# A change to a kernel

A Trainium2 kernel in raw Bass. Each change is traced through the code before it is run; then its result is given, and at the end why.

## The inputs

From the reference program:

~~~python
kernel_name = 'mk_early_fusion_d1_tok_img768_r4_32d4cd'
~~~

The reference program's inputs, by name, type and shape:

~~~text
x: float32 [8, 3, 64, 64]
txt: float32 [8, 128, 192]
L0_tok_W0: float32 [64, 48]
L0_tok_b0: float32 [64]
L0_tok_W1: float32 [64, 192]
L0_tok_b1: float32 [64]
L0_tok_W2: float32 [64, 768]
L0_tok_b2: float32 [64]
L0_tok_Wf: float32 [192, 192]
L0_tok_bf: float32 [192]
L0_tok_idx0: int32 [4096]
L0_tok_idx1: int32 [1024]
L0_tok_idx2: int32 [256]
L0_attn_w_qkv: float32 [12, 3, 192, 64]
L0_attn_w_o: float32 [768, 192]
L0_ffn_Wr: float32 [8, 192]
L0_ffn_Wi: float32 [8, 768, 192]
L0_ffn_bi: float32 [8, 768]
L0_ffn_Wo: float32 [8, 192, 768]
L0_ffn_bo: float32 [8, 192]
~~~

## The kernel

This version passes the check below. Parts that the changes do not touch are left out, as marked.

~~~python
from contextlib import ExitStack
import numpy as np
import concourse.bass as bass
from concourse import mybir
F32 = mybir.dt.float32
F32R = mybir.dt.float32r
I32 = mybir.dt.int32
U32 = mybir.dt.uint32
ALU = mybir.AluOpType
ACT = mybir.ActivationFunctionType
AX_X = mybir.AxisListType.X
# ... lines 12 to 17 stand in the diff
D = 192
KH = D // 2
MT = SEQ // P
NT = B * MT
NTOK = NT * P
HEADS, DH = 12, 64
NPAIR = HEADS // 2
DI = HEADS * DH
EMB = 64
E = 8
# ... lines 28 to 30 left out
REGION = NTOK + P
NBLK = 2 * NT + E
NBLK_LOADED = NBLK + 4
SPARE = NBLK_LOADED - 2 * NT
SLOTS = E * REGION + SPARE * P
ROW = D + 2
EPS = 1e-5
PRIMED = 1
class FillCount:
    def __init__(self, engine, free=None):
        self.engine, self.free = engine, free
        self.n, self.step_start, self.before, self.batch_first = [0, 0], [0, 0], None, None
    def enter_loop(self):
        self.before, self.n = self.n, [0, 0]
    def leave_loop(self):
        self.n = [self.before[j] + (B - 1) * self.n[j] for j in range(2)]
        self.before = None
    def count(self, j, b, n, per_batch):
        return n if self.before is None else (b - 1) * per_batch[j] + self.before[j] + n
    def done(self, j, b):
        return self.count(j, b, self.n[j], self.per_batch)
    def next(self, j, b):
        self.engine.wait_ge(self.free[j], self.done(j, b) + PRIMED)
        self.n[j] += 1
        return j
    def settled(self, b):
        for j in range(2):
            self.engine.wait_ge(self.free[j], self.done(j, b) + PRIMED)
    def settled_before_step(self, b):
        for j in range(2):
            self.engine.wait_ge(self.free[j], self.count(j, b, self.step_start[j], self.per_batch) + PRIMED)
    per_batch = (14, 13)
# ... lines 63 to 70 stand in the diff
    def sem(name):
        return ctx.enter_context(nc.semaphore(name))
    with ctx:
        h = sb(ctx, "h", [P, NT + MT, D])
        wi = sb(ctx, "wi", [KH + 1, 2, E * F])
        ident = sb(ctx, "ident", [P, P])
        tri = sb(ctx, "tri", [P, P])
        ones = sb(ctx, "ones", [P, P])
        wr = sb(ctx, "wr", [KH, 2, E])
        epsc = sb(ctx, "epsc", [P, 1])
        stats = sb(ctx, "stats", [P, NT + MT, 6])
        mv = sb(ctx, "mv", [P, NT + MT, 2])
        rstd = sb(ctx, "rstd", [P, NT + MT])
# ... lines 84 to 106 stand in the diff
        ya = sb(tk, "ya", [P, B * TOK_IMG])
        yb = sb(tk, "yb", [EMB, B * TOK_IMG])
        a1 = sb(tk, "a1", [64, TOK_IMG])
        a2 = sb(tk, "a2", [P, B, TOK_IMG])
        w0 = sb(tk, "w0", [48, EMB])
        w1 = sb(tk, "w1", [96, 2, EMB])
        w2 = sb(tk, "w2", [96, 8, EMB])
        wfa = sb(tk, "wfa", [P, D])
        wfb = sb(tk, "wfb", [EMB, D])
        bca = sb(tk, "bca", [P, 1])
# ... lines 117 to 128 stand in the diff
        pT = sb(at, "pT", [P, MT, SEQ])
# ... lines 130 to 162 stand in the diff
        bo_bc = sb(mo, "bo_bc", [P, E * D])
        xr = [sb(mo, f"xr{u}", [P, ROW]) for u in range(2)]
        dst = [sb(mo, f"dst{u}", [P, 2]) for u in range(2)]
        dst_next = [sb(mo, f"dst_next{u}", [P, 2]) for u in range(2)]
        xT = [sb(mo, f"xT{u}", [KH + 1, 2, P]) for u in range(2)]
        hs = sb(mo, "hs", [P, F])
        hT = sb(mo, "hT", [P, FT, P])
# ... lines 170 to 181 stand in the diff
        a_xn = sem("batch_normalised")
        x_full = [sem("projection0_ready"), sem("projection1_ready")]
        x_hi = [sem("projection0_high_part_ready"), sem("projection1_high_part_ready")]
        w_split, w_high = sem("attention_weights_split"), sem("attention_weights_high_parts")
        x_free = [sem("projection0_copied"), sem("projection1_copied")]
        s_full, s_max, exp_done = sem("scores_ready"), sem("max_ready"), [sem(f"exp_done{m}") for m in range(MT)]
        r_ready, p_ready, p_free = sem("sum_inverted"), sem("probs_ready"), [sem("probs0_used"), sem("probs1_used")]
        t_full, t_free = sem("probs_transposed"), [sem("transpose0_copied"), sem("transpose1_copied")]
        o_full, o_free = sem("head_pair_ready"), sem("head_pair_copied")
        h_done = sem("attention_added")
        r_ln, r_copy, r_gap, r_exp, r_masks, r_slot, r_free, r_end, r_blk = map(sem, (
            "router_input_ready", "routed_rows_copied", "logit_gap_ready", "gap_exp_ready", "choice_masks_ready",
            "slots_ready", "routed_rows_free", "pad_slots_ready", "block_experts_ready"))
        r_chain = sem("router_dve_step")
        s_scat, s_pads = sem("rows_scattered"), sem("padding_scattered")
        s_rconst, s_rpad = sem("router_constants_loaded"), sem("padding_rows_loaded")
        b_load = [sem("block_loaded0"), sem("block_loaded1")]
        b_x, b_xev, b_h, b_g, b_t, b_tev, b_y, b_yev, b_yw = map(sem, (
            "block_transposed", "block_transpose_copied", "hidden_ready", "gelu_done", "hidden_transposed",
            "hidden_transpose_copied", "expert_out_ready", "expert_bias_added", "expert_out_weighted"))
        b_addr, b_dst = sem("next_addresses_copied"), sem("addresses_ready")
        y_free = [sem("result0_free"), sem("result1_free")]
        b_scat = [sem("result_scattered0"), sem("result_scattered1")]
        z_load = [sem("results_loaded0"), sem("results_loaded1")]
        z_chain, z_sum, z_out = sem("first_result_added"), sem("output_tile_ready"), sem("output_stored")
        primed = [*x_free, *exp_done, *p_free, *t_free, o_free, r_free, b_xev, b_tev, b_yev, *y_free]
        block = ctx.enter_context(nc.Block())
        h_flat = h[:].rearrange("p t d -> p (t d)")
        def staged(kt, part):
            if kt == 0:
                return oT[0:KH, 2 * part:2 * part + 2, :].rearrange("p a b -> p (a b)")
# ... lines 213 to 223 stand in the diff
                sp.dma_start(dst_[:], src).then_inc(s_tokw, 16)
            sp.dma_start(wfa[:], WfT[0:P, :]).then_inc(s_tokw, 16)
            sp.dma_start(wfb[:], WfT[P:D, :]).then_inc(s_tokw, 16)
            sp.dma_start(bca[0:EMB, :], b0).then_inc(s_tokw, 16)
# ... lines 228 to 250 stand in the diff
            def first_slot(n):
                return sp.value_load(brow[0:1, bass.ds(n, 1)], min_val=0, max_val=SLOTS - P)
            for u in range(2):
                sp.dma_start(xr[u][:], xg[bass.ds(first_slot(u), P), :]).then_inc(b_load[u], 16)
            with sp.Fori(0, NBLK // 2) as i:
                for u in range(2):
# ... lines 257 to 259 left out
                    sp.dma_start(xr[u][:], xg[bass.ds(slot, P), :]).then_inc(b_load[u], 16)
# ... lines 261 to 264 left out
            for b in range(B):
# ... lines 266 to 268 left out
                for c in range(2):
                    src = z[c * NTOK + b * SEQ:c * NTOK + (b + 1) * SEQ, :].rearrange("(m p) d -> p m d", p=P)
                    sp.dma_start(zc[c][b % 2][:], src).then_inc(z_load[b % 2], 16)
# ... lines 272 to 277 left out
        @block.gpsimd
        def _(pool):
            for s in primed:
                pool.sem_inc(s, PRIMED)
# ... lines 282 to 299 stand in the diff
                    pool.memset(kz[i][0][s][DH:P, :].bitcast(F32), 0.0).then_inc(s_setup, 1)
                    pool.memset(kz[i][1][s][0:DH, :].bitcast(F32), 0.0).then_inc(s_setup, 1)
            def scatter_rows(r):
                pool.wait_ge(r_copy, r + 1)
                pool.wait_ge(r_slot, r + 1)
                pool.nop(nofuse=True)
                for c in range(2):
                    for m in range(MT):
                        pool.indirect_dma_start(out=xg, out_offset=bass.IndirectOffsetOnAxis(ap=sloti[:, c, m:m + 1], axis=0),
                                                in_=rows[c][:, m, :], in_offset=None).then_inc(s_scat, 16)
                pool.wait_ge(s_scat, 16 * 2 * MT * (r + 1) if isinstance(r, int) else r * (16 * 2 * MT) + 16 * 2 * MT)
                pool.sem_inc(r_free, 1)
# ... lines 312 to 322 stand in the diff
            with pool.Fori(0, NBLK // 2) as i:
                for u in range(2):
                    pool.wait_ge(b_yw, 2 * i + u + 1)
                    pool.nop(nofuse=True)
                    pool.indirect_dma_start(out=z, out_offset=bass.IndirectOffsetOnAxis(ap=dst[u][:, 0:1].bitcast(I32), axis=0),
                                            in_=yv[u][:], in_offset=None).then_inc(b_scat[u], 16)
                    pool.wait_ge(b_scat[u], 16 * (i + 1))
                    pool.sem_inc(y_free[u], 1)
# ... lines 331 to 383 stand in the diff
                last.then_inc(t_pe, 1)
                k += 1
            for b in range(0, B, 2):
                start_product(k)
                for j in range(2):
                    last = pe.matmul(bank[k % 4][0:EMB, j * TOK_IMG:(j + 1) * TOK_IMG],
# ... lines 390 to 399 stand in the diff
                    k += 1
            PB = [bank[0], bank[1]]
# ... lines 402 to 408 stand in the diff
            fills = FillCount(pe, x_free)
            def split_product(o, lhsT, rhs, kts):
                steps_ = [(kt, a, c) for kt in range(kts) for a, c in PARTS]
                for i, (kt, a, c) in enumerate(steps_):
                    last = pe.matmul(o, lhsT(kt, a), rhs(kt, c), start=i == 0, stop=i == len(steps_) - 1)
                return last
            def transpose_tokens(b, nth):
                pe.wait_ge(a_xn, nth + 1)
                for kt in range(2):
                    o = PB[fills.next(kt, b)]
                    for m in range(MT):
                        last = pe.transpose(o[0:KH, m * P:(m + 1) * P], xnb[:, m, kt * KH:(kt + 1) * KH], ident[:])
                    last.then_inc(x_full[kt], 1)
            def values(b, m, j):
                o = PB[fills.next(j, b)]
                c0 = 2 * DI + j * 384
                split_product(o[:, 0:384], lambda kt, a: xb[a][:, kt, m * P:(m + 1) * P],
                              lambda kt, c: wq[c][:, kt, c0:c0 + 384], 2).then_inc(x_full[j], 1)
# ... lines 427 to 455 left out
            def route_rank(b, r):
# ... lines 457 to 459 left out
                pe.matmul(o[:, E * MT:2 * E * MT], ones[:], msum[:], start=True, stop=True).then_inc(x_full[1], 1)
# ... lines 461 to 494 left out
            def batch(b, route):
                for n in range(HEADS):
# ... lines 497 to 506 left out
                    if n % 2 == 0:
                        pe.wait_ge(o_free, b * NPAIR + p + PRIMED)
# ... lines 509 to 522 left out
                pe.wait_ge(o_free, b * NPAIR + NPAIR + PRIMED)
# ... lines 524 to 555 left out
            pe.wait_ge(s_moew, 64)
            pe.wait_ge(s_setup, 13)
# ... lines 558 to 561 left out
            with pe.Fori(0, NBLK // 2) as i:
                ex = [expert_of_block(2 * i + u) for u in range(3)]
                for u in range(2):
                    n = 2 * i + u
                    for f in range(2):
                        pe.wait_ge(b_g, 2 * n + f + 1)
                        pe.wait_ge(b_tev, 2 * n + PRIMED)
                        for j in range(3):
                            last = pe.transpose(TT[f][:, j * P:(j + 1) * P], hs[:, (3 * f + j) * P:(3 * f + j + 1) * P], ident[:])
# ... lines 571 to 574 left out
                    for j in range(FT):
                        if j % 3 == 0:
                            pe.wait_ge(b_tev, 2 * n + j // 3 + 1 + PRIMED)
                        last = pe.matmul(YB[u][:, 0:D], hT[:, j, :], wo2[:, bass.ds(ex[u] * FT + j, 1), :].rearrange("p o d -> p (o d)"),
# ... lines 579 to 581 left out
        def _(act):
            def tok_copy(k, out_, in_, bias=None):
                act.wait_ge(t_pe, k + 1)
                act.wait_ge(t_ev, k)
                if bias is None:
# ... lines 587 to 624 stand in the diff
                seen.n[j] += 1
            def tokens(b):
                for kt in range(2):
                    full(kt, b)
                    act.activation(xb[0][:, kt, :], bank[kt][0:KH, 0:SEQ], ACT.Copy).then_inc(x_hi[kt], 1)
            def values(b, m, j):
                if j == 0:
                    full(0, b)
                    act.activation(v[:, m, 0:384], bank[0][:, 0:384], ACT.Copy).then_inc(x_free[0], 1)
                else:
                    seen.n[1] += 1
            def projected(b, p, j):
                full(j, b)
                if j == 0:
                    act.activation(qT[p % 2][0][:], bank[0][:, 0:SEQ], ACT.Copy, scale=DH ** -0.5).then_inc(x_hi[0], 1)
                else:
                    act.activation(kz[p % 2][0][0][0:DH, :], bank[1][0:DH, 0:SEQ], ACT.Copy)
                    act.activation(kz[p % 2][1][0][DH:P, :], bank[1][DH:P, 0:SEQ], ACT.Copy).then_inc(x_hi[1], 1)
            def logits_copied(b):
                full(0, b)
                act.activation(logits[:].rearrange("p t e -> p (t e)"), bank[0][:, 0:MT * E], ACT.Copy).then_inc(x_free[0], 1)
            def ranks_copied(b):
                full(1, b)
                act.activation(rank[:].rearrange("p a n -> p (a n)"), bank[1][:, 0:2 * E * MT], ACT.Copy).then_inc(x_free[1], 1)
            def route_transposed(b, kt):
                full(kt, b)
                act.activation(xt[:, kt, :], bank[kt][0:KH, 0:SEQ], ACT.Copy).then_inc(x_free[kt], 1)
# ... lines 652 to 685 left out
            def copy_rows(r):
                act.wait_ge(r_ln, r + 1)
                act.activation(rows[1][:, :, 0:D], rows[0][:, :, 0:D], ACT.Copy).then_inc(r_copy, 1)
            def gap_exp(r):
                act.wait_ge(r_gap, r + 1)
                act.activation(wts[:, 1, :], wts[:, 0, :], ACT.Exp).then_inc(r_exp, 1)
            def batch(b, route):
                for n in range(HEADS):
                    act.wait_ge(p_free[(n + 1) % 2], b * (HEADS // 2) + (n + 1) // 2 + PRIMED)
                    for j in range(2):
                        e = n * MT + j
                        act.wait_ge(t_full, b * HEADS * MT + e + 1)
                        act.activation(pT[:, j, :], bank[5 + e % 2][:, 0:SEQ], ACT.Copy).then_inc(t_free[e % 2], 1)
# ... lines 699 to 725 left out
            with act.Fori(0, NBLK // 2) as i:
                for u in range(2):
                    for f in range(2):
                        act.wait_ge(b_h, 4 * i + 2 * u + f + 3)
# ... lines 730 to 769 stand in the diff
                dve.wait_ge(x_hi[j], highs.done(j, b) + 1)
                highs.n[j] += 1
                seen.n[j] += 1
            def full(j, b):
                dve.wait_ge(x_full[j], seen.done(j, b) + 1)
                seen.n[j] += 1
            def normalised(nth):
                for m in range(MT):
                    t = nth * MT + m
                    last = dve.tensor_scalar(xnb[:, m, :], h_flat[:, bass.ds(t * D, D)], mv[:, bass.ds(t, 1), 0:1].rearrange("p o d -> p (o d)"),
                                             rstd[:, bass.ds(t, 1)], ALU.subtract, ALU.mult)
                last.then_inc(a_xn, 1)
            def tokens(b):
                for kt in range(2):
                    high(kt, b)
                    dve.tensor_tensor(xb[1][:, kt, :], bank[kt][0:KH, 0:SEQ], xb[0][:, kt, :].bitcast(F32), ALU.subtract).then_inc(x_free[kt], 1)
# ... lines 786 to 802 left out
            def step(instruction, r, last=False):
                steps[0] += 1
                instruction.then_inc(r_chain, 1)
                dve.wait_ge(r_chain, r * STEPS + steps[0])
            v_, y, q = (rs[:, i, :] for i in range(3))
            def route_norm(b, r):
                steps[0] = 0
                for j in range(2):
                    dve.wait_ge(x_free[j], seen.done(j, b) + PRIMED)
# ... lines 812 to 837 left out
            def route_choose(b, r):
                seen.n[0] += 1
                dve.wait_ge(x_free[0], seen.done(0, b) + PRIMED)
# ... lines 841 to 848 left out
            def route_masks(r):
                dve.tensor_tensor(wts[:, 0, :], mx8[:, :, 1], mx8[:, :, 0], ALU.subtract).then_inc(r_gap, 1)
# ... lines 851 to 856 left out
                dve.tensor_tensor(msum[:], m01[:, 0].rearrange("p e t -> p (e t)"), m01[:, 1].rearrange("p e t -> p (e t)"), ALU.add).then_inc(r_masks, 1)
# ... lines 858 to 865 left out
            def route_slots(b, r):
                seen.n[1] += 1
                dve.wait_ge(x_free[1], seen.done(1, b) + PRIMED)
# ... lines 869 to 881 left out
                dve.tensor_copy(sloti[:], slotf[:]).then_inc(r_slot, 1)
# ... lines 883 to 915 left out
            def row_max(b, n, m):
                dve.wait_ge(s_full, b * HEADS * MT + n * MT + m + 1)
                dve.tensor_reduce(nmax[:, n % 2, m:m + 1], bank[2 + m][:, 0:SEQ], AX_X, ALU.max, negate=True).then_inc(s_max, 1)
            def pair_copied(b, p):
                dve.wait_ge(o_full, b * NPAIR + p + 1)
                dve.tensor_copy(oT[:, p, :], bank[7][:, 0:SEQ]).then_inc(o_free, 1)
            def normalise(b, n):
                for m in range(MT):
                    dve.wait_ge(exp_done[m], b * HEADS + n + 1 + PRIMED)
                dve.reciprocal(rinv[:, n % 2, :], rsum[:, n % 2, :]).then_inc(r_ready, 1)
# ... lines 926 to 935 left out
            projected(0, 0, 1)
            projected(0, 1, 0)
            projected(0, 1, 1)
# ... lines 939 to 945 stand in the diff
                    for m in range(MT):
                        row_max(b, n + 1, m)
                    if n % 2 == 0 and n > 0:
# ... lines 949 to 955 left out
                    dve.tensor_copy(pT[:, 2, :], bank[5 + e % 2][:, 0:SEQ]).then_inc(t_free[e % 2], 1)
# ... lines 957 to 959 left out
                pair_copied(b, NPAIR - 1)
# ... lines 961 to 965 left out
                for m in range(MT):
                    full(m % 2, b)
                    t = b * MT + m
                    dst_ = h_flat[:, bass.ds(t * D, D)]
                    dve.tensor_tensor(dst_, dst_, bank[m % 2][:, 0:D], ALU.add).then_inc(x_free[m % 2], 1)
# ... lines 971 to 983 left out
            dve.engine_nop().then_inc(h_done, B * MT)
# ... lines 985 to 988 left out
            route_rows(r)
            seen.n = [seen.n[j] + 1 for j in range(2)]
            route_choose(B, r)
# ... lines 992 to 1000 stand in the diff
            step(dve.tensor_copy(nbf[:], nbi[:]), r)
            step(dve.tensor_tensor_scan(binc[:], ones[:, 0:E], nbf[:], 0.0, ALU.mult, ALU.add), r)
            step(dve.tensor_tensor(bcmp[:], binc[0:1, :].rearrange("p (o e) -> p o e", o=1).broadcast_to([1, NBLK_LOADED, E]), bn[:], ALU.is_le), r)
            step(dve.tensor_reduce(bexf[:], bcmp[:], AX_X, ALU.add), r)
            step(dve.tensor_scalar(bexf[:], bexf[:], float(E - 1), None, ALU.min), r)
            step(dve.tensor_copy(bex[:], bexf[:]), r)
            step(dve.tensor_scalar(nbf[:], nbf[:], -float(P), float(REGION), ALU.mult, ALU.add), r)
            step(dve.tensor_tensor(bcmp[:], bcmp[:], nbf[0:1, :].rearrange("p (o e) -> p o e", o=1).broadcast_to([1, NBLK_LOADED, E]), ALU.mult), r)
            step(dve.tensor_reduce(bexf[:], bcmp[:], AX_X, ALU.add), r)
            step(dve.tensor_scalar(bn[:, :, 0], bn[:, :, 0], float(P), None, ALU.mult), r)
            step(dve.tensor_tensor(bexf[:], bexf[:], bn[:, :, 0], ALU.add), r)
            step(dve.tensor_copy(brow[:], bexf[:]), r)
            dve.engine_nop().then_inc(r_blk, 1)
            def block_copy(u, it):
                dve.wait_ge(b_x, 2 * it + u + 1)
                dve.tensor_copy(xT[u][0:KH, :, :], bank[6][0:KH, 0:2 * P].rearrange("p (k n) -> p k n", k=2)).then_inc(b_xev, 1)
            def address_copy(u, it):
                dve.wait_ge(b_load[u], 16 * (it + 1))
                dve.tensor_copy(dst_next[u][:].bitcast(I32), xr[u][:, D:ROW].bitcast(I32)).then_inc(b_addr, 1)
            dve.wait_ge(s_moew, 64)
# ... lines 1021 to 1023 left out
            with dve.Fori(0, NBLK // 2) as i:
                ex = [dve.value_load(bex[0:1, bass.ds(2 * i + u, 1)], min_val=0, max_val=E - 1) for u in range(2)]
                for u in range(2):
# ... lines 1027 to 1032 left out
                    dve.tensor_copy(dst[u][:].bitcast(I32), dst_next[u][:].bitcast(I32)).then_inc(b_dst, 1)
                    dve.wait_ge(b_y, 2 * i + u + 1)
                    dve.tensor_tensor(yv[u][:], bank[4 + u][:, 0:D], bo_bc[:, bass.ds(ex[u] * D, D)], ALU.add).then_inc(b_yev, 1)
# ... lines 1036 to 1039 left out
            for b in range(B):
                dve.wait_ge(z_load[b % 2], 32 * (b // 2 + 1))
                hb = h[:, b * MT:(b + 1) * MT, :]
                dve.tensor_tensor(hb, hb, zc[0][b % 2][:], ALU.add).then_inc(z_chain, 1)
                dve.wait_ge(z_chain, b + 1)
                dve.tensor_tensor(hb, hb, zc[1][b % 2][:], ALU.add).then_inc(z_sum, 1)
def interpolation(n_in, n_out):
# ... lines 1047 to 1049 left out
    hi = np.minimum(lo + 1, n_in - 1)
    w = (pos - lo).astype(np.float32)
    m = np.zeros((n_in, n_out), np.float32)
    m[lo, np.arange(n_out)] += np.float32(1.0) - w
    m[hi, np.arange(n_out)] += w
    return m
def shape_constants():
    a1 = interpolation(64, TOK_IMG)
    a2 = interpolation(16, TOK_IMG)
    big = np.zeros((P, B, TOK_IMG), np.float32)
    for b in range(B):
        big[16 * b:16 * b + 16, b] = a2
    p = np.arange(P)
    dest = np.stack([c * NTOK + np.arange(NT)[None, :] * P + p[:, None] for c in range(2)], 1).astype(np.int32)
    pads = np.zeros((P, E, ROW), np.float32)
    pads[:, :, D] = (2 * NTOK + np.arange(E)[None, :] * P + p[:, None]).astype(np.int32).view(np.float32)
# ... lines 1066 to 1072 stand in the diff
        "expert_of": np.broadcast_to(np.arange(E, dtype=np.float32)[None, :, None], (P, E, MT)).copy(),
        "keep": np.broadcast_to((np.arange(E * MT) % MT != 0).astype(np.float32), (P, E * MT)).copy(),
# ... lines 1075 to 1081 stand in the diff
def kernel(x, txt, L0_tok_W0, L0_tok_b0, L0_tok_W1, L0_tok_b1, L0_tok_W2, L0_tok_b2, L0_tok_Wf, L0_tok_bf,
           L0_tok_idx0, L0_tok_idx1, L0_tok_idx2, L0_attn_w_qkv, L0_attn_w_o, L0_ffn_Wr, L0_ffn_Wi, L0_ffn_bi,
           L0_ffn_Wo, L0_ffn_bo):
    import concourse.bacc as bacc
    from concourse.bass_utils import run_bass_kernel_spmd
    x = np.asarray(x)
    def patches(p):
        n = IMG // p
        return x.reshape(B, CH, n, p, n, p).transpose(2, 4, 0, 3, 5, 1)
    def halves(w):
        return w.reshape(2, KH, -1).transpose(1, 0, 2)
    a = np.asarray
# ... lines 1094 to 1100 stand in the diff
        "W2T": a(L0_tok_W2).T.reshape(8, 96, EMB).transpose(1, 0, 2), "b2": a(L0_tok_b2).reshape(-1, 1),
        "WfT": a(L0_tok_Wf).T, "bf": a(L0_tok_bf).reshape(1, -1),
        "idx0": a(L0_tok_idx0), "idx1": a(L0_tok_idx1), "idx2": a(L0_tok_idx2),
        "wqkv": halves(a(L0_attn_w_qkv).transpose(2, 1, 0, 3).reshape(D, 3 * DI)),
        "wo": a(L0_attn_w_o).reshape(NPAIR, P, D).transpose(1, 0, 2),
        "WrT": halves(a(L0_ffn_Wr).T),
        "WiT": halves(a(L0_ffn_Wi).transpose(2, 0, 1).reshape(D, E * F)),
        "bi": a(L0_ffn_bi).reshape(1, -1),
        "WoT": a(L0_ffn_Wo).transpose(0, 2, 1).reshape(E * FT, P, D).transpose(1, 0, 2),
        "bo": a(L0_ffn_bo).reshape(1, -1),
# ... lines 1111 to 1114 left out
    for name, value in arrays.items():
        value = np.ascontiguousarray(value)
        given["in_" + name] = value
        aps[name] = nc.dram_tensor("in_" + name, value.shape, mybir.dt.from_np(value.dtype), kind="ExternalInput").ap()
    aps["xg"] = nc.dram_tensor("routed_rows", (SLOTS, ROW), F32, kind="Internal").ap()
    aps["z"] = nc.dram_tensor("routed_results", (2 * NTOK + (E + SPARE) * P, D), F32, kind="Internal").ap()
    aps["out"] = nc.dram_tensor("out_0", (B, SEQ, D), F32, kind="ExternalOutput").ap()
# ... lines 1122 to 1124 left out
~~~

## The check

Each version is built for the chip and then run in the instruction-level simulator with its race detector on. The run must end, and the outputs must be finite and agree with the reference within bounds. A version can fail by a data race, a semaphore race, a deadlock, NaN or inf, wrong values, a read of memory that it has not written, or a refusal by the build. The simulator fills memory that was never written with NaN and refuses most reads of bytes that still belong to an earlier tile.

## Change 1, to the kernel above

~~~diff
--- before.py
+++ after.py
@@ -12,6 +12,7 @@
 P = 128
 B = 8
 IMG, CH, GP = 64, 3, 16
+G1, G2 = 8, 2
 TOK_IMG = IMG * IMG // GP
 TOK_TXT = 128
 SEQ = TOK_IMG + TOK_TXT
@@ -63,8 +64,8 @@
 class SplitCount(FillCount):
     per_batch = (7, 7)
 def fused_layer_kernel(nc, xp0, xp1, xp2, txt, W0T, b0, W1T, b1, W2T, b2, WfT, bf, idx0, idx1, idx2,
-                       wqkv, wo, WrT, WiT, bi, WoT, bo, base2, ident_c, tri_c, A1, A2, expert_of, keep,
-                       region_c, place_c, block_no, dest_c, pad_rows, spare_rows, xg, z, out):
+                       wqkv, wo, WrT, WiT, bi, WoT, bo, ident_c, tri_c, A1, A2, expert_of, keep,
+                       region_c, block_no, dest_c, pad_rows, spare_rows, xg, z, out):
     ctx = ExitStack()
     def sb(stack, name, shape, dt=F32):
         return stack.enter_context(nc.sbuf_tensor(name, shape, dt))
@@ -84,23 +85,22 @@
         dest = sb(ctx, "dest", [P, 2, NT], I32)
         eo = sb(ctx, "eo", [P, E, MT])
         kp = sb(ctx, "kp", [P, E * MT])
-        place = sb(ctx, "place", [P, 1])
         nxt = sb(ctx, "nxt", [P, E])
         bn = sb(ctx, "bn", [1, NBLK_LOADED, E])
         bex = sb(ctx, "bex", [1, NBLK_LOADED], I32)
         brow = sb(ctx, "brow", [1, NBLK_LOADED], I32)
         tk = ExitStack()
         i0 = sb(tk, "i0", [P, 2, GP], I32)
-        i1 = sb(tk, "i1", [64, GP], I32)
-        i2 = sb(tk, "i2", [P, GP], I32)
-        i2b = sb(tk, "i2b", [P, GP], I32)
+        i1 = sb(tk, "i1", [P, G1], I32)
+        i2 = sb(tk, "i2", [P, G2], I32)
         g0 = sb(tk, "g0", [P, 2, GP, B * 3])
-        g1 = sb(tk, "g1", [64, GP, B * 12])
-        g2 = sb(tk, "g2", [P, GP, 48])
+        g1 = sb(tk, "g1", [P, G1, B * 12])
+        g2 = sb(tk, "g2", [P, G2, B * 48])
         g0b = sb(tk, "g0b", [P, 2, B, GP * 3])
-        g1b = sb(tk, "g1b", [64, B, GP * 12])
-        g0t = sb(tk, "g0t", [48, B * TOK_IMG])
-        g1t = sb(tk, "g1t", [96, 2, 512])
+        g1b = sb(tk, "g1b", [P, B, G1 * 12])
+        g2b = sb(tk, "g2b", [P, B, G2 * 48])
+        g0t = sb(tk, "g0t", [48, B * P])
+        g1t = sb(tk, "g1t", [96, B, P])
         g2t = sb(tk, "g2t", [96, 8, P])
         e1 = sb(tk, "e1", [64, 512])
         e2 = sb(tk, "e2", [P, EMB])
@@ -117,12 +117,35 @@
         bcb = sb(tk, "bcb", [EMB, 1])
         bf_bc = sb(tk, "bf_bc", [P, D])
         tk.close()
+        ro = ExitStack()
+        rows = [sb(ro, f"rows{c}", [P, MT, ROW]) for c in range(2)]
+        xt = sb(ro, "xt", [KH, 2, SEQ])
+        mv2 = sb(ro, "mv2", [P, MT, 2])
+        rs = sb(ro, "rs", [P, 3, MT])
+        rsi = sb(ro, "rsi", [P, MT], I32)
+        logits = sb(ro, "logits", [P, MT, E])
+        mx8 = sb(ro, "mx8", [P, MT, 8])
+        ix8 = sb(ro, "ix8", [P, MT, 8], U32)
+        ixf = sb(ro, "ixf", [P, 2, MT])
+        m01 = sb(ro, "m01", [P, 2, E, MT])
+        msum = sb(ro, "msum", [P, E * MT])
+        rank = sb(ro, "rank", [P, 2, E * MT])
+        inc = sb(ro, "inc", [P, E * MT])
+        slotf = sb(ro, "slotf", [P, 2, MT])
+        sloti = sb(ro, "sloti", [P, 2, MT], I32)
+        wts = sb(ro, "wts", [P, 2, MT])
+        tmp = sb(ro, "tmp", [P, 2, E * MT])
+        base = sb(ro, "base", [P, E])
+        nbi = sb(ro, "nbi", [P, E], I32)
+        nbf = sb(ro, "nbf", [P, E])
+        binc = sb(ro, "binc", [P, E])
+        ends = sb(ro, "ends", [1, E], I32)
+        pads = sb(ro, "pads", [P, E, ROW])
+        bcmp = sb(ro, "bcmp", [1, NBLK_LOADED, E])
+        bexf = sb(ro, "bexf", [1, NBLK_LOADED])
         at = ExitStack()
-        wq = [sb(at, f"wq{s}", [KH, 2, 3 * DI], F32R) for s in range(2)]
-        wot = sb(at, "wot", [P, NPAIR, D])
         xnb = sb(at, "xnb", [P, MT, D])
         xb = [sb(at, f"xb{s}", [KH, 2, SEQ], F32R) for s in range(2)]
-        v = sb(at, "v", [P, MT, DI])
         qT = [[sb(at, f"qT{i}{s}", [P, SEQ], F32R) for s in range(2)] for i in range(2)]
         kz = [[[sb(at, f"kz{i}{j}{s}", [P, SEQ], F32R) for s in range(2)] for j in range(2)] for i in range(2)]
         pr = [sb(at, f"pr{i}", [P, MT, SEQ]) for i in range(2)]
@@ -130,33 +153,10 @@
         nmax = sb(at, "nmax", [P, 2, MT])
         rsum = sb(at, "rsum", [P, 2, MT])
         rinv = sb(at, "rinv", [P, 2, MT])
+        wot = sb(at, "wot", [P, NPAIR, D])
+        wq = [sb(at, f"wq{s}", [KH, 2, 3 * DI], F32R) for s in range(2)]
+        v = sb(at, "v", [P, MT, DI])
         oT = sb(at, "oT", [P, NPAIR, SEQ])
-        rows = [sb(at, f"rows{c}", [P, MT, ROW]) for c in range(2)]
-        xt = sb(at, "xt", [KH, 2, SEQ])
-        mv2 = sb(at, "mv2", [P, MT, 2])
-        rs = sb(at, "rs", [P, 3, MT])
-        rsi = sb(at, "rsi", [P, MT], I32)
-        logits = sb(at, "logits", [P, MT, E])
-        mx8 = sb(at, "mx8", [P, MT, 8])
-        ix8 = sb(at, "ix8", [P, MT, 8], U32)
-        ixf = sb(at, "ixf", [P, 2, MT])
-        m01 = sb(at, "m01", [P, 2, E, MT])
-        msum = sb(at, "msum", [P, E * MT])
-        rank = sb(at, "rank", [P, 2, E * MT])
-        inc = sb(at, "inc", [P, E * MT])
-        slotf = sb(at, "slotf", [P, 2, MT])
-        sloti = sb(at, "sloti", [P, 2, MT], I32)
-        wts = sb(at, "wts", [P, 2, MT])
-        tmp = sb(at, "tmp", [P, 2, E * MT])
-        base = sb(at, "base", [P, E])
-        nbi = sb(at, "nbi", [P, E], I32)
-        nbf = sb(at, "nbf", [P, E])
-        binc = sb(at, "binc", [P, E])
-        padf = sb(at, "padf", [P, E])
-        padi = sb(at, "padi", [P, E], I32)
-        pads = sb(at, "pads", [P, E, ROW])
-        bcmp = sb(at, "bcmp", [1, NBLK_LOADED, E])
-        bexf = sb(at, "bexf", [1, NBLK_LOADED])
         at.close()
         mo = ExitStack()
         wo2 = sb(mo, "wo2", [P, E * FT, D])
@@ -170,12 +170,16 @@
         yv = [sb(mo, f"yv{u}", [P, D]) for u in range(2)]
         zc = [[sb(mo, f"z{c}{u}", [P, MT, D]) for u in range(2)] for c in range(2)]
         mo.close()
+        ro.close()
         bank = [ctx.enter_context(nc.psum_tensor(f"bank{i}", [P, 512], F32)) for i in range(8)]
-        s_idx, s_const, s_g, s_i2, s_tokw, s_txt, s_moew = map(sem, (
-            "indices_loaded", "constants_loaded", "patches_gathered", "level2_index_ready",
+        s_idx, s_const, s_tokw, s_txt, s_moew = map(sem, (
+            "indices_loaded", "constants_loaded",
             "tokenizer_weights_loaded", "text_loaded", "expert_weights_loaded"))
         s_attw, s_xginit = sem("attention_weights_loaded"), sem("slots_initialised")
         s_setup = sem("constants_set")
+        s_g1, s_g2 = sem("patches1_gathered"), sem("patches2_gathered")
+        s_g0 = [sem("patches0_gathered0"), sem("patches0_gathered1")]
+        s_wot = sem("output_weights_loaded")
         t_grp = sem("patches_regrouped")
         t_pe, t_ev, t_h = sem("tokenizer_product_ready"), sem("tokenizer_product_copied"), sem("image_tokens_ready")
         ln_chain, ln_var, ln_std, ln_rstd = sem("ln_dve_step"), sem("variances_ready"), sem("std_ready"), sem("rstd_ready")
@@ -213,11 +217,11 @@
             return v[0:KH, part, :]
         @block.sync
         def _(sp):
+            for a in range(GP // G1):
+                sp.dma_start(i1[64 * a:64 * a + 64, :], idx1.rearrange("(t a j) -> a t j", j=G1, t=64)[a]).then_inc(s_idx, 16)
+            for a in range(GP // G2):
+                sp.dma_start(i2[16 * a:16 * a + 16, :], idx2.rearrange("(t a j) -> a t j", j=G2, t=16)[a]).then_inc(s_idx, 16)
             sp.dma_start(i0[:], idx0.rearrange("(a t i) -> t a i", a=2, i=GP)).then_inc(s_idx, 16)
-            sp.dma_start(i1[:], idx1.rearrange("(t i) -> t i", i=GP)).then_inc(s_idx, 16)
-            for b in range(B):
-                sp.dma_start(i2[16 * b:16 * b + 16, :], idx2.rearrange("(t i) -> t i", i=GP)).then_inc(s_idx, 16)
-            sp.dma_start(i2b[:], base2).then_inc(s_idx, 16)
             for dst_, src in ((ident, ident_c), (tri, tri_c), (wr, WrT)):
                 sp.dma_start(dst_[:], src).then_inc(s_const, 16)
             for dst_, src in ((w0, W0T), (w1, W1T), (w2, W2T), (a1, A1), (a2, A2)):
@@ -228,23 +232,28 @@
             sp.dma_start(bca[EMB:P, :], b1).then_inc(s_tokw, 16)
             sp.dma_start(bcb[:], b2).then_inc(s_tokw, 16)
             sp.dma_start(bf_bc[:], bf.broadcast_to([P, D])).then_inc(s_tokw, 16)
+            for kt in range(2):
+                for part in range(3):
+                    sp.dma_start(staged(kt, part), wqkv[:, kt, part * DI:(part + 1) * DI]).then_inc(s_attw, 16)
             for b in range(B):
                 sp.dma_start(h[:, b * MT + 2, :], txt[b]).then_inc(s_txt, 16)
             sp.dma_start(wi[0:KH, :, :], WiT).then_inc(s_moew, 16)
             sp.dma_start(wi[KH:KH + 1, 1, :], bi).then_inc(s_moew, 16)
-            for dst_, src in ((eo, expert_of), (kp, keep), (nxt, region_c), (place, place_c), (bn, block_no), (dest, dest_c)):
+            for dst_, src in ((eo, expert_of), (kp, keep), (nxt, region_c), (bn, block_no), (dest, dest_c)):
                 sp.dma_start(dst_[:], src).then_inc(s_rconst, 16)
             sp.dma_start(xg[E * REGION:SLOTS, :], spare_rows).then_inc(s_xginit, 16)
             sp.wait_ge(t_h, 16)
-            for kt in range(2):
-                for part in range(3):
-                    sp.dma_start(staged(kt, part), wqkv[:, kt, part * DI:(part + 1) * DI]).then_inc(s_attw, 16)
-            sp.dma_start(wot[:], wo).then_inc(s_attw, 16)
+            sp.dma_start(wot[:], wo).then_inc(s_wot, 16)
             sp.dma_start(pads[:], pad_rows).then_inc(s_rpad, 16)
             sp.wait_ge(h_done, B * MT)
             sp.dma_start(wo2[:], WoT).then_inc(s_moew, 16)
             sp.dma_start(bo_bc[:], bo.broadcast_to([P, E * D])).then_inc(s_moew, 16)
             sp.wait_ge(s_xginit, 16)
+            sp.wait_ge(s_rpad, 16)
+            sp.wait_ge(r_end, 1)
+            for e in range(E):
+                end = sp.value_load(ends[0:1, e:e + 1], min_val=0, max_val=SLOTS - P)
+                sp.dma_start(xg[bass.ds(end, P), :], pads[:, e, :]).then_inc(s_pads, 16)
             sp.wait_ge(s_scat, 16 * 2 * NT)
             sp.wait_ge(s_pads, 16 * E)
             sp.wait_ge(r_blk, 1)
@@ -282,18 +291,17 @@
             pool.memset(ones[:], 1.0).then_inc(s_setup, 1)
             pool.memset(epsc[:], EPS).then_inc(s_setup, 1)
             pool.memset(h[:, NT:NT + MT, :], 0.0).then_inc(s_setup, 1)
-            pool.wait_ge(s_idx, 16 * (B + 3))
-            pool.tensor_tensor(i2[:], i2[:], i2b[:], ALU.add).then_inc(s_i2, 1)
-            for i in range(GP):
-                for a in range(2):
+            pool.wait_ge(s_idx, 16 * (GP // G1 + GP // G2 + 1))
+            for j in range(G1):
+                pool.indirect_dma_start(out=g1[:, j, :], out_offset=None, in_=xp1,
+                                        in_offset=bass.IndirectOffsetOnAxis(ap=i1[:, j:j + 1], axis=0)).then_inc(s_g1, 16)
+            for j in range(G2):
+                pool.indirect_dma_start(out=g2[:, j, :], out_offset=None, in_=xp2,
+                                        in_offset=bass.IndirectOffsetOnAxis(ap=i2[:, j:j + 1], axis=0)).then_inc(s_g2, 16)
+            for a in range(2):
+                for i in range(GP):
                     pool.indirect_dma_start(out=g0[:, a, i, :], out_offset=None, in_=xp0,
-                                            in_offset=bass.IndirectOffsetOnAxis(ap=i0[:, a, i:i + 1], axis=0)).then_inc(s_g, 16)
-                pool.indirect_dma_start(out=g1[:, i, :], out_offset=None, in_=xp1,
-                                        in_offset=bass.IndirectOffsetOnAxis(ap=i1[:, i:i + 1], axis=0)).then_inc(s_g, 16)
-            pool.wait_ge(s_i2, 1)
-            for i in range(GP):
-                pool.indirect_dma_start(out=g2[:, i, :], out_offset=None, in_=xp2,
-                                        in_offset=bass.IndirectOffsetOnAxis(ap=i2[:, i:i + 1], axis=0)).then_inc(s_g, 16)
+                                            in_offset=bass.IndirectOffsetOnAxis(ap=i0[:, a, i:i + 1], axis=0)).then_inc(s_g0[a], 16)
             pool.wait_ge(t_h, 16)
             for i in range(2):
                 for s in range(2):
@@ -312,11 +320,6 @@
             with pool.Fori(1, B) as b:
                 scatter_rows(b - 1)
             scatter_rows(B - 1)
-            pool.wait_ge(s_rpad, 16)
-            pool.wait_ge(r_end, 1)
-            for e in range(E):
-                pool.indirect_dma_start(out=xg, out_offset=bass.IndirectOffsetOnAxis(ap=padi[:, e:e + 1], axis=0),
-                                        in_=pads[:, e, :], in_offset=None).then_inc(s_pads, 16)
             pool.wait_ge(h_done, B * MT)
             for u in range(2):
                 pool.memset(xT[u][KH:KH + 1, 1, :], 1.0).then_inc(s_setup, 1)
@@ -331,53 +334,33 @@
         @block.tensor
         def _(pe):
             pe.wait_ge(s_const, 48)
-            pe.wait_ge(s_g, 16 * 4 * GP)
-            pe.wait_ge(t_grp, 3)
             k = 0
-            def start_product(first):
-                if first >= 4:
-                    pe.wait_ge(t_ev, first - 3)
-            for b in range(0, B, 2):
-                start_product(k)
-                for j in range(4):
-                    last = pe.transpose(bank[k % 4][0:48, j * P:(j + 1) * P],
-                                        g0b[:, j % 2, b + j // 2, :], ident[:])
-                last.then_inc(t_pe, 1)
-                k += 1
-            for kt in range(2):
-                start_product(k)
-                for b in range(B):
-                    last = pe.transpose(bank[k % 4][0:96, b * 64:(b + 1) * 64],
-                                        g1b[:, b, kt * 96:(kt + 1) * 96], ident[0:64, 0:64])
-                last.then_inc(t_pe, 1)
-                k += 1
-            for kt in range(2):
-                start_product(k)
-                for j in range(4):
-                    last = pe.transpose(bank[k % 4][0:96, j * P:(j + 1) * P],
-                                        g2[:, (kt * 4 + j) * 2:(kt * 4 + j) * 2 + 2, :].rearrange("p i c -> p (i c)"), ident[:])
-                last.then_inc(t_pe, 1)
-                k += 1
+            def start_product(first, needs=0):
+                if max(first - 3, needs) > 0:
+                    pe.wait_ge(t_ev, max(first - 3, needs))
+            for level, src in ((1, g1b), (2, g2b)):
+                pe.wait_ge(t_grp, level)
+                for b in range(0, B, 4):
+                    start_product(k)
+                    for j in range(4):
+                        last = pe.transpose(bank[k % 4][0:96, j * P:(j + 1) * P], src[:, b + j, :], ident[:])
+                    last.then_inc(t_pe, 1)
+                    k += 1
             pe.wait_ge(s_tokw, 16 * 11)
-            pe.wait_ge(t_ev, 6)
+            start_product(k, 2)
             for b in range(B):
                 for kt in range(2):
-                    last = pe.matmul(bank[k % 4][0:64, b * 64:(b + 1) * 64], g1t[:, kt, b * 64:(b + 1) * 64], w1[:, kt, :],
+                    last = pe.matmul(bank[k % 4][0:64, b * 64:(b + 1) * 64], g1t[:, b, kt * 64:(kt + 1) * 64], w1[:, kt, :],
                                      start=kt == 0, stop=kt == 1)
             last.then_inc(t_pe, 1)
             k += 1
-            pe.wait_ge(t_ev, 8)
+            start_product(k, 4)
             for kt in range(8):
                 last = pe.matmul(bank[k % 4][:, 0:EMB], g2t[:, kt, :], w2[:, kt, :], start=kt == 0, stop=kt == 7)
             last.then_inc(t_pe, 1)
             k += 1
             for b in range(0, B, 2):
-                start_product(k)
-                pe.matmul(bank[k % 4][0:EMB, :], w0[:], g0t[:, b * TOK_IMG:(b + 2) * TOK_IMG],
-                          start=True, stop=True).then_inc(t_pe, 1)
-                k += 1
-            for b in range(0, B, 2):
-                start_product(k)
+                start_product(k, 5)
                 for j in range(2):
                     last = pe.matmul(bank[k % 4][EMB:P, j * TOK_IMG:(j + 1) * TOK_IMG],
                                      e1[:, (b + j) * 64:(b + j + 1) * 64], a1[:], start=True, stop=True)
@@ -390,10 +373,21 @@
                                      e2[:], a2[:, b + j, :], start=True, stop=True)
                 last.then_inc(t_pe, 1)
                 k += 1
-            pe.wait_ge(t_ev, 22)
-            for b in range(B):
-                for a in range(2):
+            for a in range(2):
+                pe.wait_ge(t_grp, 3 + a)
+                for b in range(0, B, 4):
                     start_product(k)
+                    for j in range(4):
+                        last = pe.transpose(bank[k % 4][0:48, j * P:(j + 1) * P], g0b[:, a, b + j, :], ident[:])
+                    last.then_inc(t_pe, 1)
+                    k += 1
+                for b in range(0, B, 4):
+                    start_product(k, k - (1 if b == 0 else 2))
+                    pe.matmul(bank[k % 4][0:EMB, :], w0[:], g0t[:, b * P:(b + 4) * P],
+                              start=True, stop=True).then_inc(t_pe, 1)
+                    k += 1
+                for b in range(B):
+                    start_product(k, k - b - (1 if b < 4 else 0))
                     c0 = b * TOK_IMG + a * P
                     pe.matmul(bank[k % 4][:, 0:D], ya[:, c0:c0 + P], wfa[:], start=True, stop=False)
                     pe.matmul(bank[k % 4][:, 0:D], yb[:, c0:c0 + P], wfb[:], start=False, stop=True).then_inc(t_pe, 1)
@@ -402,7 +396,7 @@
             SB = bank[2:5]
             TB = bank[5:7]
             OB = bank[7]
-            pe.wait_ge(s_attw, 16 * 7)
+            pe.wait_ge(s_wot, 16)
             pe.wait_ge(w_split, 6)
             pe.wait_ge(s_setup, 11)
             PARTS = ((0, 0), (0, 1), (1, 0))
@@ -587,38 +581,42 @@
                     act.activation(out_, in_, ACT.Copy).then_inc(t_ev, 1)
                 else:
                     act.activation(out_, in_, ACT.Identity, bias=bias).then_inc(t_ev, 1)
+            for kt in range(2):
+                for part in range(3):
+                    if kt == part == 0:
+                        act.wait_ge(s_attw, 16 * 6)
+                    act.activation(wq[0][:, kt, part * DI:(part + 1) * DI], staged(kt, part), ACT.Copy).then_inc(w_high, 1)
             act.wait_ge(s_tokw, 16 * 11)
             k = 0
-            for j in range(4):
-                tok_copy(k, g0t[:, j * 512:(j + 1) * 512], bank[k % 4][0:48, :])
+            for half in range(2):
+                tok_copy(k, g1t[:, 4 * half:4 * half + 4, :].rearrange("p b t -> p (b t)"), bank[k % 4][0:96, :])
                 k += 1
-            for kt in range(2):
-                tok_copy(k, g1t[:, kt, :], bank[k % 4][0:96, :])
-                k += 1
-            for kt in range(2):
-                tok_copy(k, g2t[:, kt * 4:(kt + 1) * 4, :].rearrange("p a b -> p (a b)"), bank[k % 4][0:96, :])
+            for half in range(2):
+                tok_copy(k, g2t[:, :, 64 * half:64 * half + 64].rearrange("p a (b t) -> p b a t", t=16),
+                         bank[k % 4][0:96, :].rearrange("p (b a t) -> p b a t", a=8, t=16))
                 k += 1
             tok_copy(k, e1[:], bank[k % 4][0:64, :])
             k += 1
             tok_copy(k, e2[:], bank[k % 4][:, 0:EMB])
             k += 1
             for j in range(4):
-                tok_copy(k, ya[0:EMB, j * 512:(j + 1) * 512], bank[k % 4][0:EMB, :], bca[0:EMB, :])
-                k += 1
-            for j in range(4):
                 tok_copy(k, ya[EMB:P, j * 512:(j + 1) * 512], bank[k % 4][EMB:P, :], bca[EMB:P, :])
                 k += 1
             for j in range(4):
                 tok_copy(k, yb[:, j * 512:(j + 1) * 512], bank[k % 4][0:EMB, :], bcb[:])
                 k += 1
+            for a in range(2):
+                for half in range(2):
+                    tok_copy(k, g0t[:, half * 512:(half + 1) * 512], bank[k % 4][0:48, :])
+                    k += 1
+                for half in range(2):
+                    tok_copy(k, ya[0:EMB, :].rearrange("p (b a t) -> p b a t", a=2, t=P)[:, 4 * half:4 * half + 4, a, :],
+                             bank[k % 4][0:EMB, :].rearrange("p (b t) -> p b t", t=P), bca[0:EMB, :])
+                    k += 1
+                k += B
             act.wait_ge(s_setup, 2)
             act.wait_ge(ln_var, 1)
             act.activation(rstd[:], mv[:, :, 1], ACT.Sqrt, bias=epsc[:]).then_inc(ln_std, 1)
-            for kt in range(2):
-                for part in range(3):
-                    if kt == part == 0:
-                        act.wait_ge(s_attw, 16 * 7)
-                    act.activation(wq[0][:, kt, part * DI:(part + 1) * DI], staged(kt, part), ACT.Copy).then_inc(w_high, 1)
             seen = FillCount(act)
             def full(j, b):
                 act.wait_ge(x_full[j], seen.done(j, b) + 1)
@@ -730,40 +728,46 @@
                         act.activation(hs[:, f * FH:(f + 1) * FH], bank[f][:, 0:FH], ACT.Gelu).then_inc(b_g, 1)
         @block.vector
         def _(dve):
-            dve.wait_ge(s_g, 16 * 4 * GP)
-            for a in range(2):
-                dve.tensor_copy(g0b[:, a].rearrange("p b (i c) -> p i b c", c=3),
-                                g0[:, a].rearrange("p i (b c) -> p i b c", c=3)).then_inc(t_grp, 1)
-            dve.tensor_copy(g1b[:].rearrange("p b (i c) -> p i b c", c=12),
-                            g1[:].rearrange("p i (b c) -> p i b c", c=12)).then_inc(t_grp, 1)
-            dve.wait_ge(s_tokw, 16 * 11)
-            k = 22
-            for b in range(B):
-                for a in range(2):
-                    dve.wait_ge(t_pe, k + 1)
-                    dve.tensor_tensor(h[:, b * MT + a, :], bank[k % 4][:, 0:D], bf_bc[:], ALU.add).then_inc(t_ev, 1)
-                    k += 1
-            dve.wait_ge(t_ev, 38)
-            dve.engine_nop().then_inc(t_h, 16)
-            def layer_stats(done):
-                for t in range(NT + MT):
-                    last = dve.bn_stats(stats[:, t, :], h[:, t, :])
-                last.then_inc(ln_chain, 1)
-                dve.wait_ge(ln_chain, done)
-                for t in range(NT + MT):
-                    last = dve.bn_aggr(mv[:, t, :], stats[:, t, :])
-                last.then_inc(ln_var, 1)
-                dve.wait_ge(ln_var, done)
-            dve.wait_ge(s_txt, 16 * B)
-            layer_stats(1)
-            dve.wait_ge(ln_std, 1)
-            dve.reciprocal(rstd[:], rstd[:]).then_inc(ln_rstd, 1)
-            dve.wait_ge(ln_rstd, 1)
             for kt in range(2):
                 for part in range(3):
                     dve.wait_ge(w_high, kt * 3 + part + 1)
                     cols = slice(part * DI, (part + 1) * DI)
                     dve.tensor_tensor(wq[1][:, kt, cols], staged(kt, part), wq[0][:, kt, cols].bitcast(F32), ALU.subtract).then_inc(w_split, 1)
+            dve.wait_ge(s_g1, 16 * G1)
+            dve.tensor_copy(g1b[:].rearrange("p b (i c) -> p i b c", c=12),
+                            g1[:].rearrange("p i (b c) -> p i b c", c=12)).then_inc(t_grp, 1)
+            dve.wait_ge(s_g2, 16 * G2)
+            dve.tensor_copy(g2b[:].rearrange("p b (i c) -> p i b c", c=48),
+                            g2[:].rearrange("p i (b c) -> p i b c", c=48)).then_inc(t_grp, 1)
+            def layer_stats(tiles):
+                for t in tiles:
+                    last = dve.bn_stats(stats[:, t, :], h[:, t, :])
+                return last
+            dve.wait_ge(s_txt, 16 * B)
+            dve.wait_ge(s_setup, 3)
+            layer_stats([b * MT + 2 for b in range(B)] + list(range(NT, NT + MT)))
+            dve.wait_ge(s_tokw, 16 * 11)
+            for a in range(2):
+                dve.wait_ge(s_g0[a], 16 * GP)
+                dve.tensor_copy(g0b[:, a].rearrange("p b (i c) -> p i b c", c=3),
+                                g0[:, a].rearrange("p i (b c) -> p i b c", c=3)).then_inc(t_grp, 1)
+                k = 14 + a * 12 + 4
+                for b in range(B):
+                    dve.wait_ge(t_pe, k + 1)
+                    dve.tensor_tensor(h[:, b * MT + a, :], bank[k % 4][:, 0:D], bf_bc[:], ALU.add).then_inc(t_ev, 1)
+                    k += 1
+                dve.wait_ge(t_ev, k)
+                if a == 1:
+                    dve.engine_nop().then_inc(t_h, 16)
+                last = layer_stats([b * MT + a for b in range(B)])
+            last.then_inc(ln_chain, 1)
+            dve.wait_ge(ln_chain, 1)
+            for t in range(NT + MT):
+                last = dve.bn_aggr(mv[:, t, :], stats[:, t, :])
+            last.then_inc(ln_var, 1)
+            dve.wait_ge(ln_std, 1)
+            dve.reciprocal(rstd[:], rstd[:]).then_inc(ln_rstd, 1)
+            dve.wait_ge(ln_rstd, 1)
             seen = FillCount(dve)
             highs = SplitCount(dve)
             def high(j, b):
@@ -939,7 +943,7 @@
             for m in range(MT):
                 row_max(0, 0, m)
             normalise(0, 0)
-            dve.wait_ge(s_rconst, 16 * 6)
+            dve.wait_ge(s_rconst, 16 * 5)
             def batch(b, route):
                 for n in range(HEADS):
                     p = n // 2
@@ -992,9 +996,8 @@
             route_masks(r)
             route_weights(r)
             route_slots(B, r)
-            last = dve.tensor_scalar(padf[:], nxt[:], place[:], None, ALU.add)
-            step(last, r)
-            dve.tensor_copy(padi[:], padf[:]).then_inc(r_end, 1)
+            step(dve.tensor_copy(ends[:], nxt[0:1, :]), r)
+            dve.engine_nop().then_inc(r_end, 1)
             step(dve.tensor_scalar(base[:], eo[:, :, 0], -float(REGION), float(P - 1), ALU.mult, ALU.add), r)
             step(dve.tensor_tensor(nbi[:], nxt[:], base[:], ALU.add), r)
             step(dve.tensor_scalar(nbi[:], nbi[:], 7, None, ALU.logical_shift_right), r)
@@ -1066,7 +1069,6 @@
     spare = np.zeros((SPARE * P, ROW), np.float32)
     spare[:, D] = (2 * NTOK + E * P + np.arange(SPARE * P)).astype(np.int32).view(np.float32)
     return {
-        "base2": np.repeat((256 * (p // 16)).astype(np.int32)[:, None], GP, 1),
         "ident_c": np.eye(P, dtype=np.float32),
         "tri_c": np.triu(np.ones((P, P), np.float32), 1),
         "A1": a1, "A2": big,
@@ -1075,7 +1077,6 @@
         "block_no": np.broadcast_to(np.arange(NBLK_LOADED, dtype=np.float32)[None, :, None], (1, NBLK_LOADED, E)).copy(),
         "dest_c": dest,
         "region_c": np.broadcast_to(REGION * np.arange(E, dtype=np.float32)[None, :], (P, E)).copy(),
-        "place_c": p.astype(np.float32)[:, None],
         "pad_rows": pads,
         "spare_rows": spare,
     }
@@ -1094,7 +1095,7 @@
     arrays = {
         "xp0": patches(1).reshape(4096, B * 3),
         "xp1": patches(2).reshape(1024, B * 12),
-        "xp2": patches(4).transpose(2, 0, 1, 3, 4, 5).reshape(B * 256, 48),
+        "xp2": patches(4).reshape(256, B * 48),
         "txt": a(txt),
         "W0T": a(L0_tok_W0).T, "b0": a(L0_tok_b0).reshape(-1, 1),
         "W1T": a(L0_tok_W1).T.reshape(2, 96, EMB).transpose(1, 0, 2), "b1": a(L0_tok_b1).reshape(-1, 1),
~~~

### Trace

1. Hunks in order.
   - Constants `G1, G2 = 8, 2`; parameters `base2` and `place_c` go.
   - The `tk` tiles are reshaped; `i2b` goes and `g2b` arrives.
   - A new stack `ro` (routing tiles) opens after `tk.close()` and stays open through `mo`. Within `at`, `wot, wq, v, oT` move to the end.
   - Semaphores: `s_g`, `s_i2` are replaced by `s_g0[2]`, `s_g1`, `s_g2`; `s_wot` is new.
   - SP: index loads are reshaped, the QKV weights are staged before `t_h`, and pad rows are written by SP through `ends`.
   - Pool: three groups of gathers; pad scatters go.
   - PE: the tokenizer is reordered, with `start_product(first, needs)`, banks `k % 4`.
   - ACT: the weight split and the copies are reordered.
   - DVE: the split, regrouping, token adds and statistics are reordered; `s_rconst` becomes 80; `ends` replaces `padi`.
   - Host: `xp2` becomes 256 x 384.

2. Index loads: `i1` takes GP // G1 = 2 loads and `i2` takes 8, plus `i0`, giving 11 x 16. Pool waits `16 * (GP // G1 + GP // G2 + 1)` = 176. That is the full count, so every index has landed. The gathers are 8, 2 and 32 (16 per `s_g0[a]`), and DVE waits 128, 32 and 256 on separate semaphores. These match.

3. Layouts: `i1` partition is 64a + t with 8 rows j, so `g1b[:, b, :]` is [128, 96]. Its transpose has columns 64a + t, and the product takes `g1t[:, b, kt * 64:(kt + 1) * 64]` with `w1[:, kt, :]`: 96 rows each. For level 2, partition is 16a + t and the copy rearranges to `g2t[:, a, b*16+t]`. `half` 0 fills columns 0..63, `half` 1 fills 64..127. Shapes agree.

4. Product numbering on PE: k = 0,1 (`g1`), 2,3 (`g2`), 4 (`e1`), 5 (`e2`), 6..9 (upper `ya`), 10..13 (`yb`). For a = 0: 14,15 transposes, 16,17 `w0` products, 18..25 tokens. For a = 1: 26,27, 28,29, 30..37. DVE's `k = 14 + a * 12 + 4` gives 18 and 30, as it should. ACT does `k += B` past the token products, and its next `act.wait_ge(t_ev, k)` demands 26, so DVE's eight increments are in. The `t_ev` order is strict, with no cycle seen.

5. Does each PE read wait for its copy?
   - `start_product(k, 2)` at k = 4 needs copies 0,1: `t_ev` 2, enough.
   - k = 5 needs copies 2,3: 4, enough.
   - k = 6 needs `e1` (copy 4): 5, enough. At k = 10, `e2` (copy 5) needs 6; first - 3 = 7, enough.
   - k = 16, b = 0: `start_product(k, k - (1 if b == 0 else 2))` gives 15. It reads `g0t[:, 0:512]`, written by copy 14, which makes `t_ev` 15. Enough.
   - k = 17, b = 4: needs = 15, and first - 3 = 14. It reads `g0t[:, 512:1024]`, written by copy 15, which makes `t_ev` 16. The wait is for 15.

6. Is k = 17 held by anything else? Between products 16 and 17 PE executes no other wait. ACT's copy 15 begins only after `act.wait_ge(t_ev, 15)`, the same value that releases both PE products. So PE's product 17 reads `g0t[:, 512:1024]` while ACT's copy 15 may still be writing it, and nothing orders the two. For a = 1 the same holds: k = 29 waits 27 where copy 27 needs 28. The engines are independent and meet only through semaphores, as the Trainium skill's architecture page (the big picture) says. This is a data race on SBUF. At a = 0 the stale bytes would be never-written ones.

7. Token products: b < 4 wait k - b - 1 = 17 (copy 16); b >= 4 wait k - b = 18 (copy 17). Both cover lower `ya`. Upper `ya` and `yb` are covered by 14 earlier increments.

8. Early staging: SP loads `staged` (in `oT`, `v`) before `t_h`, and ACT writes `wq[0]` before any tokenizer copy. Do these bytes lie beyond `tk`? Bytes per partition of `tk`: indices 128 + 32 + 8 = 168; six gather tiles 6 x 3072 = 18432; `g0t, g1t, g2t` 12288; `e1, e2` 2304; `ya, yb` 16384; `a1, a2` 9216; `w0, w1, w2` 2816; `wfa, wfb` 1536; `bca, bcb` 8; `bf_bc` 768. Total 63920.

9. `ro`: `rows` 4656, `xt` 3072, `mv2, rs, rsi` 72, `logits, mx8, ix8` 288, `ixf` 24, `m01` 192, `msum` 96, `rank` 192, `inc` 96, `slotf, sloti, wts` 72, `tmp` 192, `base, nbi, nbf, binc, ends` 160, `pads` 6208, `bcmp` 1920, `bexf` 240. Total 17480. `at` before `wq`: `xnb` 2304, `xb` 6144, `qT` 6144, `kz` 12288, `pr` 9216, `pT` 4608, three small 72, `wot` 4608. Total 45384. So `wq[0]` starts at 62864, short of 63920 by 1056 bytes if the stacks pack tightly. With 32-byte rounding the figures become 63008 and 64000, still overlapping.

10. What shares those bytes? `bf_bc` is at 63152..63920, and `bca`, `bcb` and the last 280 bytes of `wfb` sit below it. ACT's first `act.activation(wq[0][...])` waits only `s_attw` 96. The loads of `bf_bc`, `bca` and `wfb` signal `s_tokw`, which ACT waits for only afterwards. The Trainium skill's DMA page says that a queue does not order completion of its DMAs, and the copy writes the same bytes as those loads. DVE would later add a spoiled `bf_bc`. The exact allocator packing is not printed, so this rests on ordinary stack allocation.

11. Remaining places. The pad stores: SP waits `s_rpad` 16 and `r_end` 1; `r_end` follows `step(dve.tensor_copy(ends...))`, which waits its own completion. Eight stores of 16 match `s_pads` 16 * E. `pads` is loaded after `t_h`, so it does not meet `tk`.
   - The statistics: text and spare tiles wait `s_txt` 128 and `s_setup` 3; image tiles wait `t_ev` 26 and 38. `bn_aggr` waits `ln_chain` 1, raised by the last `bn_stats`.
   - `bn_aggr` signals `ln_var`, and ACT waits it before `rstd`; closed.
   - `s_setup` is 3 + 8 = 11 at PE, unchanged.

12. Forecast: two unordered pairs stand out. The overlap of `wq[0]` with the tail of `tk` comes first in time; the short wait at k = 17, 29 is certain from the printed lines whatever the packing. Both are races in SBUF, ahead of the wrong values they would also cause. The race detector should report a data race.

Verdict before the run: it fails with a data race (chance of passing: 4 in 100).

### Result

The version read memory that it had not written, or went out of bounds.

~~~text
RuntimeError: Attempt to read data for sbuf tensor bca (id: 46) accessed memory that's potentially conflicting with
  - wq0 (line 71, 
~~~

## Trying a fix

Steps 8 to 10 found the overlap: `bca` lies at 63144, and `wq[0]`, the `wq0` of the message, starts at 62864. The message is cut after `wq0`. Steps 5 and 6 found the short wait at k = 17 and 29. Step 7 missed one: nothing makes the DVE add at k = 18 follow copy 17, so its `t_ev` increment can stand in for it.

~~~diff
--- before.py
+++ after.py
@@ -90,4 +90,8 @@
         bex = sb(ctx, "bex", [1, NBLK_LOADED], I32)
         brow = sb(ctx, "brow", [1, NBLK_LOADED], I32)
+        wfb = sb(ctx, "wfb", [EMB, D])
+        bca = sb(ctx, "bca", [P, 1])
+        bcb = sb(ctx, "bcb", [EMB, 1])
+        bf_bc = sb(ctx, "bf_bc", [P, D])
         tk = ExitStack()
         i0 = sb(tk, "i0", [P, 2, GP], I32)
@@ -113,8 +117,4 @@
         w2 = sb(tk, "w2", [96, 8, EMB])
         wfa = sb(tk, "wfa", [P, D])
-        wfb = sb(tk, "wfb", [EMB, D])
-        bca = sb(tk, "bca", [P, 1])
-        bcb = sb(tk, "bcb", [EMB, 1])
-        bf_bc = sb(tk, "bf_bc", [P, D])
         tk.close()
         ro = ExitStack()
@@ -383,5 +383,5 @@
                     k += 1
                 for b in range(0, B, 4):
-                    start_product(k, k - (1 if b == 0 else 2))
+                    start_product(k, k - 1)
                     pe.matmul(bank[k % 4][0:EMB, :], w0[:], g0t[:, b * P:(b + 4) * P],
                               start=True, stop=True).then_inc(t_pe, 1)
@@ -753,4 +753,5 @@
                                 g0[:, a].rearrange("p i (b c) -> p i b c", c=3)).then_inc(t_grp, 1)
                 k = 14 + a * 12 + 4
+                dve.wait_ge(t_ev, k)
                 for b in range(B):
                     dve.wait_ge(t_pe, k + 1)
~~~

Moving 1544 bytes to `ctx` leaves `tk` at 62376, or 62400 rounded, below `wq[0]` at 62864 or 63008, so the early split stays. `k - 1` covers copies 15 and 27. The DVE wait for 18 or 30 needs only ACT copies, so it closes no cycle. The `ctx` stack grows by about 1.5 KiB, which should fit. The main risk is a second fault in the reordered routing or pad stores that the first error hid. Chance of passing: 80 in 100.

The patched version passed the check.

The run confirms that the patched version builds and passes the check; it was not run on a chip, and no hunk was tested alone. By the code it cures the overlap, the short wait and the miscount.

DVE's first adds of each pass now wait for copies 17 and 29, which gives up that overlap with ACT; the early weight split stays. The forecast's "needs only ACT copies" is false for 30: that count includes DVE's own eight earlier adds.

## Why change 1 failed

The deciding rule shows in the message: a read of `bca` is refused because its bytes may by then belong to `wq0`. Before the change SP staged the weights after `sp.wait_ge(t_h, 16)` and ACT split them after its tokenizer copies, so `tk` was dead by then.

On a chip the tokenizer bias would suffer too: by the code, partitions 0 to 95 would hold weights (not run).

The miscount has its own rule. Where every increment of a semaphore is 1, an increment that a wait did not count is safe only when it is ordered after the wait or after the increments counted. DVE's token adds raised `t_ev` with no order against copy 17. Before the change `pe.wait_ge(t_ev, 22)` held all token products until ACT's last copy, and so held the adds.

The trace in hindsight. Steps 8 to 10 found the overlap, and their sums hold. Step 12 chose the wrong failure: it called the pair "races in SBUF" and looked for an unordered access. The printed lines show that `bca` must survive until ACT's copy 29 (rows `EMB:P` until copy 9, rows `0:EMB` in copies 16, 17, 28 and 29), while ACT itself writes `wq[0]` before copy 0. No order of the loads can serve both.

Step 10 followed only "DVE would later add a spoiled `bf_bc`" and missed the earlier readers, the biases in ACT's own copies from k = 6.

The short wait of step 6 is a real second fault, which the run stopped before showing; `start_product(k, k - 1)` in the patched version removes it.

Step 7 is false, and so is step 4's "The `t_ev` order is strict". Product 22 (b = 4) waits 19, which copies 0 to 16 and two DVE adds reach while copy 17 may still be writing its part of `ya`. Product 21 waits 18, which copies 0 to 16 and one add reach, so it could also overwrite `bank[1]` while copy 17 reads it. In the patched version `dve.wait_ge(t_ev, k)` holds the add at k = 18 until copy 17 is done, so product 22 can see 19 only after it.

To carry over. When a write is moved ahead of a phase whose stack was already closed, add up both stacks in bytes and list every tile of the old phase still to be read. If the writer itself runs before such a reader, and waits order it against that reader and against the old tile's load, forecast a read of another tile's data where the simulator refuses it, as it does most such reads, not merely a race. Where two engines raise one semaphore, check that neither can fill the other's count.
